# A change to a kernel

A Trainium2 kernel in raw Bass. Each change is traced through the code before it is run; then its result is given, and at the end why.

## The inputs

From the reference program:

~~~python
kernel_name = 'mk_prb_d2_jaxref_r4_43e25d'
~~~

The reference program's inputs, by name, type and shape:

~~~text
L0_attn_x: float32 [2, 2048, 256]
L0_attn_norm1_w: float32 [256]
L0_attn_W_in: float32 [256, 1064]
L0_attn_conv_w: float32 [544, 3]
L0_attn_conv_b: float32 [544]
L0_attn_dt_bias: float32 [8]
L0_attn_A_log: float32 [8]
L0_attn_D: float32 [8]
L0_attn_norm_gate_w: float32 [512]
L0_attn_W_out: float32 [512, 256]
L0_attn_norm2_w: float32 [256]
L0_attn_mlp_w1: float32 [256, 1024]
L0_attn_mlp_b1: float32 [1024]
L0_attn_mlp_w2: float32 [1024, 256]
L0_attn_mlp_b2: float32 [256]
L0_ffn_Wq: float32 [256, 256]
L0_ffn_routers: float32 [255, 256]
L0_ffn_leaf_keys: float32 [256, 256]
L0_ffn_leaf_values: float32 [256, 256]
L0_ffn_Wout_w: float32 [256, 256]
L0_ffn_Wout_b: float32 [256]
L1_attn_in_proj_w: float32 [1156, 256]
L1_attn_conv_w: float32 [640, 1, 4]
L1_attn_conv_b: float32 [640]
L1_attn_dt_bias: float32 [4]
L1_attn_A_log: float32 [4]
L1_attn_D_param: float32 [4]
L1_attn_norm_w: float32 [512]
L1_attn_out_proj_w: float32 [256, 512]
L1_ffn_Wr: float32 [256, 8]
L1_ffn_W1: float32 [8, 256, 1024]
L1_ffn_b1: float32 [8, 1024]
L1_ffn_W2: float32 [8, 1024, 256]
L1_ffn_b2: float32 [8, 256]
~~~

## The kernel

This version passes the check below. Parts that the changes do not touch are left out, as marked.

~~~python
import concourse.bass as bass
from concourse import mybir
from contextlib import ExitStack
P = 128
D = 256
KD = D // P
DI = 512
T = 512
CH = 4
NB, SEQ = 2, 2048
NT = NB * SEQ
STEPS = NT // T
TILES = NT // P
# ... lines 14 to 19 left out
BUNCH = 16
NH1 = 4
NR = NE + NH1
# ... lines 23 to 37 left out
    def __init__(self, sem, per, base=0):
        self.sem, self.per, self.base = sem, per, base
    def wait_ge(self, eng, step, n):
        value = step * self.per + n
        if isinstance(value, int) and value <= 0:
            return
        eng.wait_ge(self.sem, value + self.base if self.base else value)
def counted(signal, per):
    return Signal(signal.sem, per, signal.base + STEPS * signal.per)
class Chain:
    def __init__(self, sem, per, base=0):
# ... lines 49 to 56 left out
    def put(self, ins):
        self.n += 1
        ins.then_inc(self.links.sem, 1)
# ... lines 60 to 63 left out
class Layer:
    def __init__(self, name, taps, state, heads, cpart, tree):
        self.name, self.taps, self.state, self.heads, self.cpart = name, taps, state, heads, cpart
        self.hp = DI // heads
# ... lines 68 to 75 left out
        for c in range(CH):
            if c + 1 < CH:
                order += [f"z{c+1}", f"xt{c+1}"]
            order += [f"inter{c}", f"state{c}"]
# ... lines 80 to 87 left out
def program(nc, d, out):
    ctx = ExitStack()
    with ctx:
        def sb(name, shape, dt=fp32):
            return ctx.enter_context(nc.sbuf_tensor(name, shape, dt))
# ... lines 93 to 99 left out
        def sig(name, per=1):
            return Signal(sem(name), per)
        SC = sb("SC", [P, TILES, NE])
# ... lines 103 to 108 left out
        W = []
# ... lines 110 to 129 left out
        W0BIG = sb("m0big", [P, 3, KD * DI])
# ... lines 131 to 143 left out
        hits = sb("hits", [P, TILES, NE], bf16)
# ... lines 145 to 149 left out
        w1h0 = sb("w1h0", [P, HID], fp32r)
        xb = sb("xb", [P, CH, D])
        xo = sb("xo", [P, CH, D])
        nT = sb("nT", [P, KD, T])
        xp = sb("xp", [P, CH, D])
        h = sb("h", [P, CH, D])
        h2Tl = sb("h2Tl", [P, KD, T], fp32r)
        w1h2 = sb("w1h2", [P, HID // 2], fp32r)
        lT = sb("lT", [P, KD, T])
        routing_pad = sb("routing_pad", [P, D])
        dts = sb("dts", [P, 8, CH * 8])
        ex = sb("ex", [P, 3, CH * 8])
        dtv = sb("dtv", [P, 3, CH * 8])
        mv = sb("mv", [P, CH, 2])
        st6 = sb("st6", [P, CH, 6])
        ve = sb("ve", [P, 2 * CH])
        rs = sb("rs", [P, 2 * CH])
        gs = sb("gs", [P, 2, CH])
        xn = sb("xn", [P, CH, D])
        xin = sb("xin", [P, CH, D])
        hT = sb("hT", [P, KD, T])
        xbuf = sb("xbuf", [P, 5, T + 4])
        u = sb("u", [P, 5, T])
# ... lines 173 to 179 stand in the diff
        E = sb("E", [P, 2, 8 * P])
        Xsb = sb("Xsb", [P, 2, DI])
        Xdt = sb("Xdt", [P, 2, DI])
        Xs = sb("Xs", [P, 2, DI])
        XD = sb("XD", [P, 2, DI])
        Bs = sb("Bs", [P, 2, 64])
        yb = sb("yb", [P, 2, DI])
        junk = sb("junk", [P, DI], bf16)
        ssq = sb("ssq", [P, 2 * CH])
        ry = sb("ry", [P, 2 * CH])
        yT = sb("yT", [P, CH, P])
        lp = sb("lp", [P, 2, CH, LEAVES // 2])
        leaf = sb("leaf", [P, CH, LEAVES])
        h2Th = under("h2Th", [P, KD, T], fp32r)
        h2T = sb("h2T", [P, KD, T])
        w1h3 = under("w1h3", [P, T], fp32r, skip=T)
        tt = sb("tt", [P, 2, T])
        am = sb("am", [P, HB, T])
        UB, CB = (u, am[:, 0:5, :]), (Ct, am[0:64, 5, :])
        lp1 = lp[:, :, :, :].rearrange("p a c n -> p (a c n)")
        EX = lp1[:, 0:384].rearrange("p (j n) -> p j n", j=3)
        DT, WEND, ADT, DA = (lp1[:, 384 + P * k:384 + P * (k + 1)] for k in range(4))
        leaf1 = leaf[:, :, :].rearrange("p c n -> p (c n)")
        SCT, G8, Q8 = leaf1[:, 0:256], leaf1[:, 256:384], leaf1[:, 384:392]
        dAT = E[:, 0, 512:512 + P]
        id4 = tt[:, 0, :]
# ... lines 206 to 211 stand in the diff
        wq, wrT, lvT, woT = (am[:, k, :].rearrange("p (k n) -> p k n", k=KD) for k in range(4))
        nst = sb("nst", [P, 6])
        nmv = sb("nmv", [P, CH, 2])
        nve = sb("nve", [P, CH])
        nrs = sb("nrs", [P, CH])
        sm = sb("sm", [P, 3, CH])
        sx = sb("sx", [P, 2, CH, NE])
        mamba_room.close()
        ctx = outer
        IDX = sb("IDX", [P, NE * 8], u32)
        xg = sb("xg", [P, 2, 4, ROW])
        GE = sb("GE", [P, 2, NE, TILES])
        incl = sb("incl", [P, 2, NE, TILES])
        posx = sb("posx", [P, 2, NE, TILES])
        reset = sb("reset", [P, 2, NE, TILES])
        sel = sb("sel", [P, NE, TILES])
        hif = sb("hif", [P, NE, TILES])
        lof = sb("lof", [P, NE, TILES])
        need = sb("need", [P, NE])
        iotaf = sb("iotaf", [P, P])
        iotab = sb("iotab", [P, P], bf16)
        pidx = sb("pidx", [P, 1])
        tidx = sb("tidx", [P, TILES])
        oh8 = sb("oh8", [P, TILES, 8], bf16)
        OHR = sb("OHR", [P, TILES, 16], bf16)
        OL = sb("OL", [P, 2, BUNCH, P], bf16)
# ... lines 238 to 255 left out
        bank = [ctx.enter_context(nc.psum_tensor(f"bank{k}", [P, 512], fp32)) for k in range(8)]
# ... lines 257 to 269 left out
        dA_d = nc.dram_tensor("dA_d", [2 * STEPS, 2 * NH1 * P], fp32).ap()
# ... lines 271 to 281 left out
        prepped = sem("prepped")
# ... lines 283 to 295 left out
        for L in LAYERS[0:1]:
# ... lines 297 to 317 left out
            s.xc = sig(n + "conv_silu", 6)
# ... lines 319 to 325 left out
            s.S = sig(n + "state_ready", CH + 1)
            s.y0 = sig(n + "y_sum_ready", CH)
            s.yg = sig(n + "y_gated", CH)
            s.ssq = sig(n + "y_squares", CH)
            s.ry = sig(n + "y_rms", CH)
            s.yT = sig(n + "yT_ready", CH)
            s.x2 = sig(n + "mixed", CH)
            sets.append(s)
        s0, s1, n = sets[0], Signals(), "m1_"
        s1.f_full = [sig(n + f"front_full{k}", len(LAYERS[1].front) // 2) for k in range(2)]
        s1.head_full = [sem(n + f"head_full{k}") for k in range(2)]
        s1.hT_loaded = [sig(n + f"hT_loaded{q}", 8) for q in range(2)]
        s1.x_loaded = [sig(n + f"x_loaded{q}", 8) for q in range(2)]
        s1.dA_stored, s1.thr_stored, s1.thr_loaded = (sig(n + name, 16) for name in (
            "decays_stored", "threshold_stored", "threshold_loaded"))
        s1.dA_loaded = [sig(n + f"decays_loaded{half}", 16) for half in range(2)]
        s1.e_in, s1.e_out, s1.a, s1.cum_full, s1.ex, s1.w_end, s1.dA, s1.dAT_full = (counted(x, 1) for x in (
            s0.e_in, s0.e_out, s0.a, s0.cum_full, s0.ex, s0.w_end, s0.r, s0.v))
        s1.sct_full, s1.sct, s1.thr = (sig(n + name) for name in (
            "scoresT_full", "scoresT_ready", "threshold_ready"))
        s1.dAT = counted(s0.hT, 2)
        s1.xb, s1.halo, s1.u, s1.xc = (counted(x, per) for x, per in ((s0.xb, 10), (s0.halo, 5), (s0.u, 5), (s0.xc, 6)))
        s1.yo_full = counted(s0.yo_full, 2 * CH)
        (s1.zs, s1.xsb, s1.xdt, s1.xs, s1.g_full, s1.bs, s1.t1, s1.intra_full, s1.y0, s1.yg, s1.ssq, s1.ry,
# ... lines 350 to 355 stand in the diff
        xn_sig = sig("xn_ready", CH)
        h_sig = sig("h_ready", CH)
        gs_sig = sig("gate_scale_ready", 2)
        tg_sig = sig("gate_tanh", CH)
        leaf_sig = sig("leaves_ready")
        lT_sig = sig("leavesT_ready", 2)
        b_full = [sig(f"back_full{k}", len(LAYERS[0].back) // 2) for k in range(2)]
        sq2 = sig("x2_squares", CH)
        r2_sig = sig("x2_rms")
        h2_sig = sig("h2_ready", CH)
        h2T_sig = sig("h2T_ready", 2)
        h2Tl_sig = sig("h2T_low_ready", 2)
        xb_sig = sig("residual_ready", CH)
        am_sig = sig("up_silu", HB)
        x1_sig = sig("x1_ready", CH)
        rt_sig = sig("router_read", 2)
        nve_sig = sig("next_var", CH)
        nrs_sig = sig("next_rstd", CH)
        xo_sig = sig("next_xn", CH)
        nT_sig = sig("next_xnT", 2)
        smx_sig = sig("router_shifted")
        dtr_sig = sig("next_dt_kept")
        sme_sig = sig("router_exp")
# ... lines 379 to 427 left out
        def front1(eng, kind, n):
            first = 1 if n == 0 else 2 * n
            later = 2 * n + (3 if n + 1 < TILES1 else 2)
            k, count = {"z": (0, first), "xt": (1, first), "inter": (0, later), "state": (1, later)}[kind]
            s1.f_full[k].wait_ge(eng, 0, count if n >= 0 else 0)
            return bank[k]
        def front_reader(s, name):
# ... lines 435 to 437 left out
            return {"dt": (s.v, 1), "gate": (tg_sig, 2 * n + 2),
                    "bc": (s.xb, 2), "x": (s.xb, 2 * (n + 2)), "z": (s.zs, n + 1), "xt": (s.xsb, n + 1),
                    "inter": (s.t1, n + 1), "state": (s.S, n + 2)}[kind]
# ... lines 441 to 459 left out
        def filled(ins, s, L, name):
            ins.then_inc(s.f_full[front_use(L, name)[0]].sem, 1)
        def back_filled(ins, name):
            ins.then_inc(b_full[back_use(name)[0]].sem, 1)
# ... lines 464 to 473 left out
        def _(sp):
            def load(dst, src, s, n=16):
                sp.dma_start(dst, src).then_inc(s, 16)
            def rows(name, n):
# ... lines 478 to 497 left out
            load(w["dtb"][:, :], rows("m0_dtb", LAYERS[0].heads), w_dt)
            load(w["A"][:, :], rows("m0_alog", LAYERS[0].heads), w_dt)
            square_load(w["x"][:, :, :], "m0_wx", w_x)
            load(w["conv"][:, :, :], d["m0_conv"], w_x)
            load(b2[:, 0, :], rows("b2", D), w_x)
            load(b2[:, 1, :], rows("treeb", D), w_x)
            square_load(w["z"][:, :, :], "m0_wz", w_late)
            load(w["D"][:, :], rows("m0_D", LAYERS[0].heads), w_late)
# ... lines 506 to 517 left out
            load(v["dtb"][:, :], rows("m1_dtb", LAYERS[1].heads), w_rest)
            load(v["A"][:, :], rows("m1_alog", LAYERS[1].heads), w_rest)
            load(v["D"][:, :], rows("m1_D", LAYERS[1].heads), w_rest)
# ... lines 521 to 590 left out
            def load_decays(i, half):
                s1.E.wait_ge(sp, i - 1, 2 * half + 2)
                sp.dma_start(dAB[half], dA_d[2 * i + half].partition_broadcast(P)).then_inc(s1.dA_loaded[half].sem, 16)
# ... lines 594 to 638 left out
        def _(pool):
# ... lines 640 to 659 left out
            def xrows(L, s, i, c):
# ... lines 661 to 663 left out
                if c >= 2:
                    front_wait(pool, L, s, i, f"state{c-2}")
                else:
                    front_wait(pool, L, s, i - 1, f"state{c+2}")
                x3 = Xsb[:, q, :].rearrange("p (h e) -> p h e", h=nh)
                g.tensor_tensor(Xs[:, q, :].rearrange("p (h e) -> p h e", h=nh), x3,
# ... lines 670 to 675 left out
            def y_rms(L, s, i, c, ch):
# ... lines 677 to 679 left out
                ch.put(g.tensor_scalar(ry[:, c:c + 1], ssq[:, c:c + 1], 1.0 / DI, 1e-5, ALU.mult, ALU.add))
# ... lines 681 to 689 left out
            def back_rms(b, ch):
                sq2.wait_ge(pool, b, CH)
                h2_sig.wait_ge(pool, b, 0)
                part = slice(CH, 2 * CH)
# ... lines 694 to 731 left out
            def step0(f, b, n):
                L, s = LAYERS[0], sets[0]
                if b is not None:
                    h2_sig.wait_ge(pool, b, CH)
                    if f is not None:
                        s.xc.wait_ge(pool, f, 6)
# ... lines 738 to 767 left out
            def xrows1(i, c):
                q, n = c % 2, CH * i + c
                hd = slice(NH1 * n, NH1 * (n + 1))
                s1.xsb.wait_ge(pool, i, c + 1)
                s1.w_end.wait_ge(pool, 0, 1)
                front1(pool, "state", n - 2)
                x3 = Xsb[:, q, :].rearrange("p (h e) -> p h e", h=NH1)
                g.tensor_tensor(Xs[:, q, :].rearrange("p (h e) -> p h e", h=NH1), x3,
                                WEND[:, hd].unsqueeze(2).to_broadcast([P, NH1, P]), ALU.mult).then_inc(s1.xs.sem, 1)
# ... lines 777 to 781 left out
            def y_rms1(i, c):
                s1.ssq.wait_ge(pool, i, c + 1)
                s1.x2.wait_ge(pool, i, c - 3)
                g.tensor_scalar(ry[:, c:c + 1], ssq[:, c:c + 1], 1.0 / DI, 1e-5, ALU.mult, ALU.add
# ... lines 786 to 792 left out
            g.iota(tidx[:, :], pattern=[[1, TILES]], base=0, channel_multiplier=0,
# ... lines 794 to 845 left out
        def _(act):
# ... lines 847 to 864 left out
            def conv_silu(L, s, i, j):
                blk = (j - 1) % 5
                s.u.wait_ge(act, i, j + 1)
                if j == 0:
                    n, cp = L.state, L.cpart
                    a.activation(s.Ct_buf[0:n, :], s.u_buf[cp:cp + n, 4, :], ACT.Silu).then_inc(s.xc.sem, 1)
                    a.activation(s.u_buf[0:n, 4, :], s.u_buf[0:n, 4, :], ACT.Silu).then_inc(s.xc.sem, 1)
                else:
                    a.activation(s.u_buf[:, blk, :], s.u_buf[:, blk, :], ACT.Silu).then_inc(s.xc.sem, 1)
# ... lines 874 to 893 left out
            def chunk(L, s, i, c):
# ... lines 895 to 897 left out
                a.activation(zs[:, q, :], p[:, :], ACT.Silu).then_inc(s.zs.sem, 1)
# ... lines 899 to 920 left out
            def up(b, k):
                p = back_wait(act, b, f"up{k}")
                back_wait(act, b - 1, "down3")
                a.activation(am[:, k, :], p[:, :], ACT.Silu, bias=b1[:, k:k + 1]).then_inc(am_sig.sem, 1)
# ... lines 925 to 996 left out
            with act.Fori(2, STEPS - 1) as i:
                step0(i, i - 1, i + 1)
            step0(STEPS - 1, STEPS - 2, None)
            step0(None, STEPS - 1, None)
            act.drain().then_inc(phase, 1)
            act.wait_ge(phase, 5)
            def raw1(i, j):
                blk, n = (j - 1) % 5, 5 * i + j
                p = bank[2 + n % 2]
                act.wait_ge(s1.head_full[n % 2], n // 2 + 1)
                if j == 0:
                    front1(act, "xt", CH * (i - 1) - 1)
                    front1(act, "inter", CH * (i - 1) - 1)
                    s1.g_full.wait_ge(act, i - 2, CH)
                ub, w = UB[i % 2], W[1]["conv"]
                a.activation(ub[:, blk, :], p[:, :], ACT.Identity, bias=w[:, blk, 4:5],
                             scale=w[:, blk, 3:4]).then_inc(s1.xb.sem, 1)
                s1.halo.wait_ge(act, i - 1, j + 1)
                a.activation(xbuf[:, blk, 3:3 + T], p[:, :], ACT.Copy).then_inc(s1.xb.sem, 1)
            def silu1(i, j):
                blk = (j - 1) % 5
                ub, cb = UB[i % 2], CB[i % 2]
# ... lines 1019 to 1025 stand in the diff
                q, n = c % 2, CH * i + c
                p = front1(act, "z", n)
                s1.yg.wait_ge(act, i, c - 1)
                a.activation(zs[:, q, :], p[:, :], ACT.Silu).then_inc(s1.zs.sem, 1)
                p = front1(act, "xt", n)
                s1.xs.wait_ge(act, i, c - 1)
                s1.y0.wait_ge(act, i, c - 1)
                a.activation(Xsb[:, q, :], p[:, :], ACT.Copy).then_inc(s1.xsb.sem, 1)
                s1.intra_full.wait_ge(act, i, c - 1)
                for k in range(NH1):
                    ins = a.activation(Xdt[:, q, P * k:P * (k + 1)], p[:, P * k:P * (k + 1)], ACT.Copy,
                                       scale=DT[:, NH1 * n + k:NH1 * n + k + 1])
                ins.then_inc(s1.xdt.sem, 1)
            def inter_read(i, c):
                q, n = c % 2, CH * i + c
                p = front1(act, "inter", n)
                s1.yo_full.wait_ge(act, i, 2 * (c - 2) + 1)
                s1.ssq.wait_ge(act, i, c - 1)
                for k in range(NH1):
                    ins = a.activation(yb[:, q, P * k:P * (k + 1)], p[:, P * k:P * (k + 1)], ACT.Copy,
                                       scale=EX[:, 0, NH1 * n + k:NH1 * n + k + 1])
                ins.then_inc(s1.t1.sem, 1)
            def square1(i, c):
# ... lines 1049 to 1055 left out
            def high_w1(e, m):
                w1_loaded.wait_ge(act, e, 16)
                up_full.wait_ge(act, 2 * e - 1, 2 * m + 2)
                sl = slice(2 * m * P, 2 * (m + 1) * P)
                a.activation(w1h[:, :, sl], ws1[:, :, sl], ACT.Copy).then_inc(w1_high.sem, 1)
            def high_w2(e, m):
                w2_loaded.wait_ge(act, e, 16)
                down_full.wait_ge(act, 2 * e - 1, 2 * m + 2)
                sl = slice(2 * m, 2 * (m + 1))
                a.activation(w2h[:, sl, :], ws2[:, sl, :], ACT.Copy).then_inc(w2_high.sem, 1)
# ... lines 1066 to 1077 left out
            a.activation(EX, SEG[:, 0:3 * P].rearrange("p (j n) -> p j n", j=3), ACT.Exp).then_inc(s1.ex.sem, 1)
# ... lines 1079 to 1153 left out
        def _(dve):
            v = nc.vector
            count = 0
            def scale(out_, factor):
                nonlocal count
                v.tensor_scalar(out_, out_, factor, None, ALU.mult, ALU.bypass).then_inc(prepped, 1)
# ... lines 1160 to 1163 left out
            v.memset(S[:, :], 0.0).then_inc(prepped, 1)
            v.memset(Ct[:, :], 0.0).then_inc(prepped, 1)
            v.memset(xbuf[:, :, 0:4], 0.0).then_inc(prepped, 1)
            v.memset(Bs[:, :, :], 0.0).then_inc(prepped, 1)
# ... lines 1168 to 1182 left out
            def fused_weights():
# ... lines 1184 to 1186 left out
                for k in range(KD):
                    v.tensor_copy(wg[:, k, :], BACK[k][:, 0:LEAVES]).then_inc(prepped, 1)
                    v.tensor_tensor(wv[:, k, :], BACK[k][:, LEAVES:2 * LEAVES], b2[:, 0, :], ALU.add).then_inc(prepped, 1)
                    count += 2
                assert count == PREPPED_FUSED, count
                dve.wait_ge(prepped, PREPPED_FUSED)
                v.tensor_copy(ID0.rearrange("p (h t) -> p h t", h=4),
                              ident[:, :].unsqueeze(1).to_broadcast([P, 4, P])).then_inc(own, 1)
            def late_weights():
# ... lines 1196 to 1200 left out
                dve.wait_ge(prepped, PREPPED_FIRST)
            def rest_of_weights():
                nonlocal count
                dve.wait_ge(w_rest, 16 * W_REST)
                for k in range(KD):
                    for a in range(2):
                        v.tensor_scalar(W1H[k][a], w1[:, k, a * HID // 2:(a + 1) * HID // 2], n2w[:, k:k + 1], None,
                                        ALU.mult, ALU.bypass).then_inc(prepped, 1)
                        count += 1
                dve.wait_ge(prepped, count)
                for k in range(KD):
                    for a in range(2):
                        v.scalar_tensor_tensor(out=W1L[k][a], in0=w1[:, k, a * HID // 2:(a + 1) * HID // 2],
                                               scalar=n2w[:, k:k + 1], in1=W1H[k][a], op0=ALU.mult,
                                               op1=ALU.subtract).then_inc(prepped, 1)
# ... lines 1216 to 1249 left out
            def conv(L, s, i, j, ch):
# ... lines 1251 to 1253 left out
                for k in range(L.taps - 1):
                    if k:
                        ch.see(dve)
                    ins = v.scalar_tensor_tensor(out=s.u_buf[:, blk, :], in0=xbuf[:, blk, k:k + T],
                                                 scalar=w[:, blk, k:k + 1], in1=s.u_buf[:, blk, :], op0=ALU.mult,
                                                 op1=ALU.add)
                    if k < L.taps - 2:
                        ch.put(ins)
                    else:
                        ins.then_inc(s.u.sem, 1)
# ... lines 1264 to 1276 left out
            def softplus(L, s, i, ch):
                n, w = CH * L.heads, W[LAYERS.index(L)]
                x, _, ratio, square, series, positive, log_decay = (dts[:, k, 0:n] for k in range(7))
                def op(ins):
                    ch.put(ins)
                    ch.see(dve)
# ... lines 1283 to 1298 left out
            def start(L, s, i):
# ... lines 1300 to 1304 left out
                s.S.wait_ge(dve, i, 0)
                v.tensor_scalar(S[:, :], S[:, :], flags[0:64, bass.ds(i, 1)], None,
                                ALU.mult).then_inc(s.S.sem, 1)
# ... lines 1308 to 1331 left out
            def chunk(L, s, i, c, ch):
                q, nh, hp = c % 2, L.heads, L.hp
                s.g_full.wait_ge(dve, i, c + 1)
                if c >= 2:
                    front_wait(dve, L, s, i, f"state{c-2}")
                else:
                    front_wait(dve, L, s, i - 1, f"state{c+2}")
                v.tensor_copy(Bs[:, q, 0:L.state], BTP0[q][:, 0:L.state]).then_inc(s.bs.sem, 1)
# ... lines 1340 to 1353 left out
            def sums(L, s, i, c, ch):
                q, nh, hp, n = c % 2, L.heads, L.hp, 64
                ex3 = s.ex_buf[:, :, c * nh:(c + 1) * nh]
                p = front_wait(dve, L, s, i, f"inter{c}")
# ... lines 1358 to 1367 left out
                s.S.wait_ge(dve, i, c + 1)
                s3 = S[:, :].rearrange("p (h e) -> p h e", h=nh)
# ... lines 1370 to 1376 left out
                p = front_wait(dve, L, s, i, f"state{c}")
                v.tensor_tensor(S[:, :], S[:, :], p[0:n, :], ALU.add).then_inc(s.S.sem, 1)
# ... lines 1379 to 1492 left out
                    v.tensor_tensor(SC[:, bass.ts(b, CH), :], sx[:, 1, :, :],
                                    sm[:, 2, :].unsqueeze(2).to_broadcast([P, CH, NE]),
                                    ALU.mult).then_inc(sc_sig.sem, 1)
                    dveb.end()
            v.memset(dAT0[:, 0:1], 0.0).then_inc(own, 1)
            norm(0)
            dt_weights()
            layer_norm(LAYERS[0], sets[0], 0, x_weights)
            fused_weights()
            late_weights()
            dve.wait_ge(own, 2)
            dt_raw(LAYERS[0], sets[0], 0)
            dt_steps(LAYERS[0], sets[0], 0)
            step0(1, 0, None)
            step0(2, 1, 0)
            with dve.Fori(2, STEPS - 1) as i:
                step0(i + 1, i, i - 1)
            step0(None, STEPS - 1, STEPS - 2)
            rest_of_mixer()
            step0(None, None, STEPS - 1)
            dve.drain().then_inc(phase, 1)
            dve.wait_ge(phase, 5)
            dve1.begin(0)
# ... lines 1516 to 1522 stand in the diff
                v.memset(bits[:, j:j + 1], j + 1).then_inc(prepped, 1)
                v.memset(bitsf[:, j:j + 1], float(j + 1)).then_inc(prepped, 1)
            v.memset(dAT[:, 0:1], 0.0).then_inc(s1.dAT.sem, 1)
            v.tensor_copy(b2s[:, :, :].rearrange("p q n -> p (q n)").rearrange("p (a n) -> p a n", n=64),
                          ident[0:64, 64:P].unsqueeze(1).to_broadcast([64, 8, 64])).then_inc(bias_steps.sem, 1)
            x, e, ratio, square, series, positive, log_decay = L1T
            dtr_sig.wait_ge(dve, STEPS, 0)
            op(v.tensor_tensor(x.rearrange("p (t h) -> p t h", h=NH1), RT[:, :, :],
                               W[1]["dtb"][:, :].unsqueeze(1).to_broadcast([P, TILES, NH1]), ALU.add))
            v.scalar_tensor_tensor(out=e, in0=x, scalar=-1.0, in1=x, op0=ALU.mult, op1=ALU.min
                                   ).then_inc(s1.e_in.sem, 1)
            v.tensor_copy(id4.rearrange("p (h t) -> p h t", h=NH1),
                          ident[:, :].unsqueeze(1).to_broadcast([P, NH1, P])).then_inc(prepped, 1)
            op(v.tensor_reduce(Q8, ident[:, :].rearrange("p (a b) -> p b a", b=NE), AXX, ALU.add))
            v.tensor_copy(G8.rearrange("p (a b) -> p a b", b=NE),
                          Q8.unsqueeze(1).to_broadcast([P, P // NE, NE])).then_inc(prepped, 1)
            s1.e_out.wait_ge(dve, 0, 1)
            op(v.tensor_scalar(square, e, 2.0, None, ALU.add))
            op(v.reciprocal(series, square))
            op(v.tensor_tensor(ratio, e, series, ALU.mult))
            op(v.tensor_tensor(square, ratio, ratio, ALU.mult))
            op(v.tensor_scalar(series, square, 1.0 / 17, None, ALU.mult))
# ... lines 1545 to 1550 left out
            op(v.tensor_tensor(log_decay.rearrange("p (t h) -> p t h", h=NH1), DT.rearrange("p (t h) -> p t h", h=NH1),
                               W[1]["A"][:, :].unsqueeze(1).to_broadcast([P, TILES, NH1]), ALU.mult))
# ... lines 1553 to 1556 left out
            dve.wait_ge(prepped, PREPPED + 11)
            def count(n):
# ... lines 1559 to 1565 left out
                for j in range(3):
                    ins = v.tensor_scalar(hits1, SCT, cand[:, j:j + 1].bitcast(fp32), 0.0, ALU.is_ge, ALU.add,
                                          accum_out=cnt[:, j:j + 1])
                    if j < 2:
                        op(ins)
                    else:
                        ins.then_inc(cnt_sig.sem, 1)
            def threshold(n):
# ... lines 1574 to 1580 left out
                else:
                    op(v.tensor_scalar(okm[:, 0:3], CNT, float(CAP), -1.0, ALU.is_ge, ALU.mult))
                    for j, bit in enumerate((1, 3, 1)):
                        ins = v.scalar_tensor_tensor(out=thr1[:, :], in0=okm[:, j:j + 1], scalar=bit << (28 - 2 * n),
                                                     in1=thr1[:, :], op0=ALU.bitwise_and, op1=ALU.bitwise_xor)
                        if n == 14 and j == 2:
                            ins.then_inc(s1.thr.sem, 1)
                        else:
                            op(ins)
                if n < 14:
                    count(n + 1)
            def above():
                s1.thr_loaded.wait_ge(dve, 0, 16)
                sc = SC[:, :, :].rearrange("p t e -> p e t")
                thrb = thr[:, :].bitcast(fp32).unsqueeze(2).to_broadcast([P, NE, TILES])
# ... lines 1596 to 1608 left out
            def ranks():
                dve.wait_ge(pre_read, 1)
                op(v.tensor_tensor(posx[:, :, :, :], posx[:, :, :, :], GE[:, :, :, :], ALU.subtract))
                op(v.tensor_scalar(need[:, :], incl[:, 0, :, TILES - 1], -1.0, float(CAP), ALU.mult, ALU.add))
                needb = need[:, :].unsqueeze(2).to_broadcast([P, NE, TILES])
# ... lines 1614 to 1627 left out
            def high_onehots(e):
                idx_full.wait_ge(dve, e, 0)
                op(v.tensor_tensor(oh8[:, :, :], hif[:, e, :].unsqueeze(2).to_broadcast([P, TILES, 8]),
                                   iotaf[:, 0:8].unsqueeze(1).to_broadcast([P, TILES, 8]), ALU.is_equal))
                op(v.tensor_scalar(OHR[:, :, 0:8], oh8[:, :, :], pidx[:, 0:1], None, ALU.mult))
                op(v.tensor_tensor(OHR[:, :, 8:16], oh8[:, :, :], tidx[:, :].unsqueeze(2).to_broadcast([P, TILES, 8]),
                                   ALU.mult))
            def onehot(e, k):
                if k == 0:
                    dve.wait_ge(iotas, 6)
                ins = v.tensor_scalar(OL[:, k // BUNCH, k % BUNCH, :], iotab[:, :], lof[:, e, k:k + 1], None,
                                      ALU.is_equal)
                if k % BUNCH == BUNCH - 1:
                    ins.then_inc(ol_ready.sem, 1)
# ... lines 1642 to 1646 left out
            def conv1(i, j):
                blk, ub, w = (j - 1) % 5, UB[i % 2], W[1]["conv"]
                s1.xb.wait_ge(dve, i, 2 * (j + 1))
                for k in range(3):
                    ins = v.scalar_tensor_tensor(out=ub[:, blk, :], in0=xbuf[:, blk, k:k + T],
                                                 scalar=w[:, blk, k:k + 1], in1=ub[:, blk, :], op0=ALU.mult,
                                                 op1=ALU.add)
                    if k < 2:
                        op(ins)
                    else:
                        ins.then_inc(s1.u.sem, 1)
# ... lines 1658 to 1662 left out
            def chunk1(i, c):
                q, n, half = c % 2, CH * i + c, c // 2
                s1.g_full.wait_ge(dve, i, c + 1)
                if c != 1 and i < 5:
                    threshold(3 * i + c - (c > 0))
                front1(dve, "state", n - 2)
                v.tensor_copy(Bs[:, q, :], BTP[:, 0:64]).then_inc(s1.bs.sem, 1)
                s1.dA_loaded[half].wait_ge(dve, i, 16)
                s1.intra_full.wait_ge(dve, i, c - 1)
                v.tensor_tensor_scan(E[:, q, 0:512], dAB[half][:, 512 * q:512 * (q + 1)], id4, 0.0, ALU.mult,
                                     ALU.add).then_inc(s1.E.sem, 1)
                s1.E.wait_ge(dve, i, c + 1)
                e3 = E[:, q, 0:512].rearrange("p (h t) -> p h t", h=NH1)
                v.tensor_tensor(e3, e3, GP.unsqueeze(1).to_broadcast([P, NH1, P]), ALU.mult).then_inc(s1.M.sem, 1)
            def sums1(i, c):
                q, n = c % 2, CH * i + c
                s1.t1.wait_ge(dve, i, c + 1)
                for k in range(NH1):
                    sl = slice(P * k, P * (k + 1))
                    ins = v.scalar_tensor_tensor(out=yb[:, q, sl], in0=Xsb[:, q, sl], scalar=W[1]["D"][:, k:k + 1],
                                                 in1=yb[:, q, sl], op0=ALU.mult, op1=ALU.add)
                op(ins)
                s1.intra_full.wait_ge(dve, i, c + 1)
                v.tensor_tensor(yb[:, q, :], yb[:, q, :], INTRA[:, :], ALU.add).then_inc(s1.y0.sem, 1)
                if n + 1 == CH * STEPS:
                    return
# ... lines 1689 to 1701 stand in the diff
                s1.ry.wait_ge(dve, i, c + 1)
                out_stored[c].wait_ge(dve, i - 1, 16)
                s1.x_loaded[i % 2].wait_ge(dve, i, 16 - 8 * (i % 2))
                v.scalar_tensor_tensor(out=x2[:, c, :], in0=YO2[c % 2][:, 0:D], scalar=ry[:, c:c + 1],
                                       in1=(xin, xn)[i % 2][:, c, :],
                                       op0=ALU.mult, op1=ALU.add).then_inc(s1.x2.sem, 1)
            def low_tokens(u):
                for k in range(KD):
                    xt_high.wait_ge(dve, u, k + 1)
                    v.tensor_tensor(xTl[:, k, :], bank[k][:, :], xTh[:, k, :],
                                    ALU.subtract).then_inc(xt_low.sem, 1)
            def low_w1(e, m):
                w1_high.wait_ge(dve, e, m + 1)
                sl = slice(2 * m * P, 2 * (m + 1) * P)
                v.tensor_tensor(w1l[:, :, sl], ws1[:, :, sl], w1h[:, :, sl], ALU.subtract).then_inc(w1_low.sem, 1)
            def low_w2(e, m):
                w2_high.wait_ge(dve, e, m + 1)
                sl = slice(2 * m, 2 * (m + 1))
                v.tensor_tensor(w2l[:, sl, :], ws2[:, sl, :], w2h[:, sl, :], ALU.subtract).then_inc(w2_low.sem, 1)
# ... lines 1721 to 1726 stand in the diff
            chunk1(0, 0)
            for n in range(TILES1):
                i, c = divmod(n, CH)
                following = i + 1 < STEPS
                if n + 1 < TILES1:
                    chunk1(*divmod(n + 1, CH))
                sums1(i, c)
                if following and c < 2:
                    conv1(i + 1, 3 * c)
                    conv1(i + 1, 3 * c + 1)
                if n:
                    mixed1(*divmod(n - 1, CH))
                if following and c == 0:
                    conv1(i + 1, 2)
                if n == 7:
                    bias_steps.wait_ge(dve, 0, 3)
                    v.tensor_tensor(b2s[32:32 + NE, :, :], b2f[:, :].unsqueeze(1).to_broadcast([NE, 2, D]),
                                    b2s[0:NE, :, :], ALU.subtract).then_inc(bias_steps.sem, 1)
                elif n == 22:
                    above()
                elif n == 23:
                    prefixes()
                elif n == 24:
# ... lines 1750 to 1755 left out
                elif n in (27, 28):
                    for k in range(TILES // 2):
                        onehot(0, TILES // 2 * (n - 27) + k)
# ... lines 1759 to 1814 left out
        def _(pe):
            t = nc.tensor
            def mm(out_, lhsT, rhs, first=True, last=True):
                return t.matmul(out_, lhsT, rhs, start=first, stop=last)
            pe.wait_ge(w_fuse, 16 * W_FUSE)
            for k in range(KD):
                sl = slice(k * P, (k + 1) * P)
                for j in range(KD):
                    mm(BACK[k][:, 0:LEAVES], wq[:, j, sl], wrT[:, j, :], j == 0, j == KD - 1)
                for j in range(KD):
                    last = mm(BACK[k][:, LEAVES:2 * LEAVES], lvT[:, j, sl], woT[:, j, :], j == 0, j == KD - 1)
            last.then_inc(fused_full, 1)
            pe.wait_ge(consts, 9 + NB + 1)
            def cols(c):
                return slice(c * P, (c + 1) * P)
            def dt_proj(L, s, i):
                w, n = W[LAYERS.index(L)], L.heads
                p = open_front(pe, L, s, i, "dt")
                for c in range(CH):
                    for k in range(KD):
                        last = mm(p[:, c * n:(c + 1) * n], s.hT_buf[:, k, cols(c)], w["dt"][:, k, :], k == 0,
                                  k == 1)
                filled(last, s, L, "dt")
            def in_proj(L, s, i, j):
                w, name = W[LAYERS.index(L)], L.blocks[j]
                p = open_front(pe, L, s, i, name)
                for k in range(KD):
                    lhsT = w["bc"][:, k, :] if j == 0 else w["x"][:, k, cols(j - 1)]
                    last = mm(p[:, :], lhsT, s.hT_buf[:, k, :], k == 0, k == 1)
                filled(last, s, L, name)
            def decay_log_sums(L, s, i):
# ... lines 1846 to 1848 left out
                for j, mat in enumerate((triU, strL, ones)):
                    mm(CUM[:, 32 * j:32 * j + m], mat[:, :], s.dtv_buf[:, 1, 0:m])
# ... lines 1851 to 1855 left out
            def rows_turned(L, s, i):
                for k in range(KD):
                    p = open_front(pe, L, s, i, f"hT{k}")
                    for c in range(CH):
                        if k == 0:
                            h_sig.wait_ge(pe, i, c + 1)
                        last = t.transpose(p[:, cols(c)], h[:, c, cols(k)], ident[:, :])
                    filled(last, s, L, f"hT{k}")
            def gates(L, s, i):
                for g in range(2):
                    p = open_front(pe, L, s, i, f"gate{g}")
                    for c in range(2):
                        for k in range(KD):
                            last = mm(p[:, c * LEAVES:(c + 1) * LEAVES], s.hT_buf[:, k, cols(2 * g + c)],
                                      wg[:, k, :], k == 0, k == 1)
                    filled(last, s, L, f"gate{g}")
            def chunk(L, s, i, c):
# ... lines 1873 to 1875 left out
                for k in range(KD):
                    last = mm(p[:, :], s.hT_buf[:, k, cols(c)], w["z"][:, k, :], k == 0, k == 1)
                filled(last, s, L, f"z{c}")
                if c == 0:
                    s.xc.wait_ge(pe, i, 6)
                p = open_front(pe, L, s, i, f"xt{c}")
                for k in range(CH):
                    last = t.transpose(p[:, cols(k)], s.u_buf[:, k, cols(c)], ident[:, :])
                filled(last, s, L, f"xt{c}")
                n = L.state
# ... lines 1886 to 1889 left out
                mm(GP0[q], s.u_buf[0:n, 4, cols(c)], s.Ct_buf[0:n, cols(c)])
                t.transpose(BTP0[q][:, 0:n], s.u_buf[0:n, 4, cols(c)], ident[0:n, 0:n]).then_inc(s.g_full.sem, 1)
            def recur(L, s, i, c):
                q, hp = c % 2, L.hp
                p = open_front(pe, L, s, i, f"inter{c}")
                s.S.wait_ge(pe, i, c + 1)
                filled(mm(p[:, :], s.Ct_buf[:, cols(c)], S[:, :]), s, L, f"inter{c}")
                p = open_front(pe, L, s, i, f"state{c}")
                s.bs.wait_ge(pe, i, c + 1)
                s.xs.wait_ge(pe, i, c + 1)
                filled(mm(p[0:64, :], Bs[:, q, :], Xs[:, q, :]), s, L, f"state{c}")
                s.y0.wait_ge(pe, i, c)
                s.xdt.wait_ge(pe, i, c + 1)
                for j in range(L.heads):
                    if j % 4 == 0:
                        s.M.wait_ge(pe, i, c * L.segs + j // 4 + 1)
                    last = mm(INTRA[:, j * hp:(j + 1) * hp], E0[c][:, j * P:(j + 1) * P],
                              Xdt[:, q, j * hp:(j + 1) * hp])
                last.then_inc(s.intra_full.sem, 1)
            def y_turned(L, s, i, c):
                s.yg.wait_ge(pe, i, c + 1)
                s.x2.wait_ge(pe, i, c)
                for k in range(CH):
                    last = t.transpose(YO[:, cols(k)], yb[:, c % 2, cols(k)], ident[:, :])
                last.then_inc(s.yo_full.sem, 1)
            def project(L, s, i, c):
                w = W[LAYERS.index(L)]
                s.yT.wait_ge(pe, i, c + 1)
                for k in range(CH):
                    last = mm(YO[:, 0:D], yT[:, k, :], w["out"][:, k, :], k == 0, k == CH - 1)
                last.then_inc(s.yo_full.sem, 1)
            def up(b, j):
# ... lines 1922 to 1924 left out
                for k in range(KD):
                    high, low = W1H[k][a][:, cols(n)], W1L[k][a][:, cols(n)]
                    mm(p[:, :], high, h2Th[:, k, :], k == 0, False)
                    mm(p[:, :], high, h2Tl[:, k, :], False, False)
                    last = mm(p[:, :], low, h2Th[:, k, :], False, k == KD - 1)
                back_filled(last, f"up{j}")
            def turned(b, name, src, ready, rows):
                ready.wait_ge(pe, b, rows)
                for k in range(KD):
                    p = open_back(pe, b, f"{name}{k}")
                    for c in range(CH):
                        last = t.transpose(p[:, cols(c)], src[:, c, cols(k)], ident[:, :])
                    back_filled(last, f"{name}{k}")
            def down(b, c, first, last):
                p = open_back(pe, b, f"down{c}") if first == 0 else BACK[back_use(f"down{c}")[0]]
                parts = [(lT, wv, k) for k in range(KD)] + [(am, w2, k) for k in range(HB)]
                for n in range(first, last):
                    x, w, k = parts[n]
                    ins = mm(p[:, 0:D], x[:, k, cols(c)], w[:, k, :], n == 0, n == len(parts) - 1)
                if last == len(parts):
                    back_filled(ins, f"down{c}")
            def step0(f, b, n):
# ... lines 1947 to 1956 left out
                if b is not None:
                    if isinstance(b, int) and b == 0:
                        pe.wait_ge(prepped, PREPPED_UP)
# ... lines 1960 to 1997 left out
                if b is not None:
                    for g in range(2):
                        p = open_back(pe, b, f"nT{g}")
                        xo_sig.wait_ge(pe, b, 2 * g + 2)
                        for k in range(KD):
                            for c in range(2):
                                last = t.transpose(p[:, (2 * k + c) * P:(2 * k + c + 1) * P],
                                                   xo[:, 2 * g + c, cols(k)], ident[:, :])
# ... lines 2006 to 2008 left out
                if b is not None:
                    for g in range(2):
                        p = open_back(pe, b, f"rt{g}")
                        nT_sig.wait_ge(pe, b, g + 1)
                        for c in range(2):
                            for k in range(KD):
                                last = mm(p[:, c * NR:(c + 1) * NR], nT[:, k, cols(2 * g + c)], wr[:, k, :],
# ... lines 2016 to 2018 left out
            pe.wait_ge(prepped, PREPPED_DT)
            dt_of(LAYERS[0], sets[0], 0)
            in_proj(LAYERS[0], sets[0], 0, 0)
            pe.wait_ge(prepped, PREPPED_X)
            in_proj(LAYERS[0], sets[0], 0, 1)
            pe.wait_ge(prepped, PREPPED_FIRST)
# ... lines 2025 to 2032 left out
            def in_proj1(i, j):
# ... lines 2034 to 2041 left out
                for k in range(KD):
                    lhsT = w["bc"][:, k, :] if j == 0 else w["x"][:, k, cols(j - 1)]
                    last = mm(p[:, :], lhsT, (hT, h2T)[i % 2][:, k, :], k == 0, k == 1)
                last.then_inc(s1.head_full[n % 2], 1)
            def open1(kind, n):
                if kind in ("z", "xt") and n >= 2:
                    (s1.t1, s1.S)[kind == "xt"].wait_ge(pe, 0, n - 1)
                elif kind in ("z", "xt"):
                    (s1.zs, s1.xdt)[kind == "xt"].wait_ge(pe, 0, n)
                else:
                    (s1.zs, s1.xdt)[kind == "state"].wait_ge(pe, 0, min(n + 2, TILES1))
                    if n + 1 == TILES1:
                        (s1.t1, s1.S)[kind == "state"].wait_ge(pe, 0, n)
                return bank[0 if kind in ("z", "inter") else 1]
            def filled1(ins, kind):
                ins.then_inc(s1.f_full[0 if kind in ("z", "inter") else 1].sem, 1)
            def chunk1(i, c):
                ub, cb, n = UB[i % 2], CB[i % 2], CH * i + c
                p = open1("z", n)
                for k in range(KD):
                    last = mm(p[:, :], (hT, h2T)[i % 2][:, k, cols(c)], W[1]["z"][:, k, :], k == 0, k == 1)
                filled1(last, "z")
                if c == 0:
                    s1.xc.wait_ge(pe, i, 6)
                p = open1("xt", n)
                for k in range(CH):
                    last = t.transpose(p[:, cols(k)], ub[:, k, cols(c)], ident[:, :])
                filled1(last, "xt")
                s1.bs.wait_ge(pe, i, c)
                s1.M.wait_ge(pe, i, c)
                if c != 1 and i < 5:
                    cnt_sig.wait_ge(pe, 3 * i + c - (c > 0), 1)
                    mm(CNT, G8, cnt[:, 0:3])
# ... lines 2075 to 2088 stand in the diff
                s1.xdt.wait_ge(pe, i, c + 1)
                s1.M.wait_ge(pe, i, c + 1)
                for k in range(NH1):
                    last = mm(INTRA[:, cols(k)], E[:, q, cols(k)], Xdt[:, q, cols(k)])
                last.then_inc(s1.intra_full.sem, 1)
            def y_turned1(i, c):
                s1.yg.wait_ge(pe, i, c + 1)
                s1.x2.wait_ge(pe, i, c - 1)
                for k in range(CH):
                    last = t.transpose(YO2[c % 2][:, cols(k)], yb[:, c % 2, cols(k)], ident[:, :])
                last.then_inc(s1.yo_full.sem, 1)
            def project1(i, c):
                s1.yT.wait_ge(pe, i, c + 1)
                for k in range(CH):
                    last = mm(YO2[c % 2][:, 0:D], yT[:, k, :], W[1]["out"][:, k, :], k == 0, k == CH - 1)
                last.then_inc(s1.yo_full.sem, 1)
            def slots(e, b):
                ol_ready.wait_ge(pe, 2 * e + b, 1)
                for k in range(BUNCH * b, BUNCH * (b + 1)):
                    last = mm(SLOTS[min(e, 1)], OL[:, b, k % BUNCH, :], OHR[:, k, :], k == 0, k == TILES - 1)
                if b:
                    last.then_inc(idx_full.sem, 1)
            sc_sig.wait_ge(pe, STEPS, 0)
            for k in range(2):
                last = t.transpose(YO[:, cols(k)], SC[:, 16 * k:16 * (k + 1), :].rearrange("p t e -> p (t e)"),
# ... lines 2114 to 2118 left out
            for j, mat in enumerate((triU, strL, ones)):
                last = mm(SEG[:, cols(j)], mat[:, :], ADT)
# ... lines 2121 to 2126 left out
            for n in range(TILES1):
# ... lines 2128 to 2142 left out
                if n == 23:
# ... lines 2144 to 2146 left out
                    mm(bank[2][:, :], triU[:, :], ge).then_inc(pre_full, 1)
                    mm(bank[3][:, :], ones[:, :], ge).then_inc(pre_full, 1)
# ... lines 2149 to 2153 left out
            def tokens(u):
                gathered[u % 2].wait_ge(pe, u // 2, 64)
                for k in range(KD):
                    gelu_sig.wait_ge(pe, u - 1, HB - 1 + k)
                    for c in range(4):
                        last = t.transpose(bank[k][:, cols(c)], xg[:, u % 2, c, cols(k)], ident[:, :])
# ... lines 2160 to 2166 left out
            def up(u, j):
# ... lines 2168 to 2174 left out
                for k in range(KD):
                    for n, (w, x) in enumerate(parts((w1h, xTh), (w1l, xTl))):
                        last = mm(bank[j % 2][:, :], w[:, k, cols(j)], x[:, k, :],
                                  k == 0 and n == 0, k == KD - 1 and n == 2)
                last.then_inc(up_full.sem, 1)
            def down(u, k):
                e = u // 2
                if k == 0:
                    bias_steps.wait_ge(pe, 0, 4)
                    ye_sig.wait_ge(pe, u - 1, 4)
                    for half in range(2):
                        mm(bank[2 + half][:, :], b2sel[:, e, :], b2s[:, :, :].rearrange("p q n -> p (q n)"),
# ... lines 2187 to 2190 left out
                for c in range(4):
                    for n, (x, w) in enumerate(parts((amh, w2h), (aml, w2l))):
                        last = mm(bank[2 + c // 2][:, (c % 2) * D:(c % 2 + 1) * D], x[:, k % 4, cols(c)],
# ... lines 2194 to 2209 left out
def kernel(**inputs):
# ... lines 2211 to 2215 left out
    def spread(a, rows, width):
        o = np.zeros((width,) + a.shape[1:], a.dtype)
        for at, lo, hi in rows:
# ... lines 2219 to 2225 left out
    cb = {"m0": arr("L0_attn_conv_b"), "m1": arr("L1_attn_conv_b")}
    for L, pre in zip(LAYERS, ("L0_attn_", "L1_attn_")):
        n, w = L.name, win[L.name]
        s, at = L.state, 2 * DI
        place = [(0, 0, s), (L.cpart, s, 2 * s)]
        h[n + "_wz"] = w[:, 0:DI]
        h[n + "_wx"] = w[:, DI:at]
        h[n + "_wbc"] = spread(w[:, at:at + 2 * s].T, place, P).T
        h[n + "_wdt"] = w[:, at + 2 * s:]
        taps = np.concatenate([cw[n], cb[n][:, None]], axis=1)
        taps = np.concatenate([taps[0:DI], spread(taps[DI:], place, P)], axis=0)
# ... lines 2237 to 2263 left out
~~~

## The check

Each version is built for the chip and then run in the instruction-level simulator with its race detector on. The run must end, and the outputs must be finite and agree with the reference within bounds. A version can fail by a data race, a semaphore race, a deadlock, NaN or inf, wrong values, a read of memory that it has not written, or a refusal by the build. The simulator fills memory that was never written with NaN and refuses most reads of bytes that still belong to an earlier tile.

## Change 1, to the kernel above

~~~diff
--- before.py
+++ after.py
@@ -173,7 +173,8 @@
         Ct = sb("Ct", [64, T])
         RT = sb("RT", [P, TILES, NH1])
         rtb = sb("rtb", [P, CH, NR])
-        S = sb("S", [64, DI])
+        SS = sb("S", [P, DI])
+        S, S1 = SS[0:64, :], SS[:, 0:2 * P]
         zs = sb("zs", [P, 2, DI])
         dA0b = sb("dA0b", [P, 8 * P])
         dAT0 = sb("dAT0", [CH * 8, P])
@@ -206,6 +207,7 @@
         dAB = [W0BIG[:, half, :] for half in range(2)]
         hits1 = hits[:, :, :].rearrange("p t e -> p (t e)")
         L1T = [dA0b[:, P * k:P * (k + 1)] for k in range(7)]
+        EXS = dA0b[:, 7 * P:7 * P + 2 * TILES]
         E0 = tuple((dA0b[:, :], E[:, 0, :], E[:, 1, :])[c % 3] for c in range(CH))
         W1H = ((w1h0[:, 0:HID // 2], w1h0[:, HID // 2:]), (w1h2[:, :], w1h3[:, :]))
         W1L = tuple(tuple(w1l0[:, k, a * HID // 2:(a + 1) * HID // 2] for a in range(2)) for k in range(KD))
@@ -350,6 +352,7 @@
          s1.yT, s1.x2, s1.S) = (counted(x, CH) for x in (
             s0.zs, s0.xsb, s0.xdt, s0.xs, s0.g_full, s0.bs, s0.t1, s0.intra_full, s0.y0, s0.yg, s0.ssq, s0.ry,
             s0.yT, s0.x2, s0.S))
+        s1.half = sig(n + "inter_half", CH)
         s1.E, s1.M, s1.rv = (sig(n + name, CH) for name in ("decays", "mask_ready", "y_var"))
         mv_sig = sig("var_ready")
         rs_sig = sig("rstd_ready")
@@ -1019,7 +1022,8 @@
                 s1.u.wait_ge(act, i, j + 1)
                 if j == 0:
                     a.activation(cb[0:64, :], ub[64:P, 4, :], ACT.Silu).then_inc(s1.xc.sem, 1)
-                    a.activation(ub[0:64, 4, :], ub[0:64, 4, :], ACT.Silu).then_inc(s1.xc.sem, 1)
+                    s1.xc.wait_ge(act, i, 1)
+                    a.activation(ub[:, 4, :], ub[:, 4, :], ACT.Silu).then_inc(s1.xc.sem, 1)
                 else:
                     a.activation(ub[:, blk, :], ub[:, blk, :], ACT.Silu).then_inc(s1.xc.sem, 1)
             def chunk1(i, c):
@@ -1516,7 +1520,7 @@
             def op(ins):
                 dve1.put(ins)
                 dve1.see(dve)
-            v.memset(S[:, :], 0.0).then_inc(prepped, 1)
+            v.memset(SS[:, :], 0.0).then_inc(prepped, 1)
             v.memset(xbuf[:, :, 0:4], 0.0).then_inc(prepped, 1)
             v.memset(thrf[:, :], 0.0).then_inc(prepped, 1)
             for j in range(3):
@@ -1689,13 +1693,13 @@
                 p = front1(dve, "state", n)
                 s1.S.wait_ge(dve, i, c)
                 if (n + 1) % (CH * STEPS // NB) == 0:
-                    v.memset(S[:, :], 0.0).then_inc(s1.S.sem, 1)
+                    v.memset(S1, 0.0).then_inc(s1.S.sem, 1)
                     return
-                for k in range(NH1):
+                for k in range(NH1 // 2):
                     sl = slice(P * k, P * (k + 1))
-                    ins = v.scalar_tensor_tensor(out=S[:, sl], in0=S[:, sl],
-                                                 scalar=EX[0:64, 2, NH1 * n + k:NH1 * n + k + 1],
-                                                 in1=p[0:64, sl], op0=ALU.mult, op1=ALU.add)
+                    ins = v.scalar_tensor_tensor(out=S1[:, sl], in0=S1[:, sl],
+                                                 scalar=EXS[:, 2 * n + k:2 * n + k + 1],
+                                                 in1=p[:, sl], op0=ALU.mult, op1=ALU.add)
                 ins.then_inc(s1.S.sem, 1)
             def mixed1(i, c):
                 s1.yo_full.wait_ge(dve, i, 2 * c + 2)
@@ -1721,6 +1725,10 @@
             conv1(0, 0)
             s1.ex.wait_ge(dve, 0, 1)
             v.tensor_tensor(WEND, DT, EX[:, 1, :], ALU.mult).then_inc(s1.w_end.sem, 1)
+            for half in range(2):
+                rows = slice(64 * half, 64 * (half + 1))
+                op(v.tensor_copy(EXS[rows, :].rearrange("p (t k) -> p t k", k=2),
+                                 EX[rows, 2, :].rearrange("p (t h) -> p t h", h=NH1)[:, :, 2 * half:2 * half + 2]))
             for j in range(1, 5):
                 conv1(0, j)
             count(0)
@@ -2075,14 +2083,17 @@
                 mm(GP, ub[0:64, 4, cols(c)], cb[0:64, cols(c)])
                 t.transpose(BTP[:, 0:64], ub[0:64, 4, cols(c)], ident[0:64, 0:64]).then_inc(s1.g_full.sem, 1)
             def recur1(i, c):
-                cb, n = CB[i % 2], CH * i + c
+                ub, cb, n = UB[i % 2], CB[i % 2], CH * i + c
                 s1.bs.wait_ge(pe, i, c + 1)
                 s1.S.wait_ge(pe, i, c)
                 p = open1("inter", n)
-                filled1(mm(p[:, :], cb[:, cols(c)], S[:, :]), "inter")
+                mm(p[:, 0:2 * P], cb[0:64, cols(c)], S1[0:64, :]).then_inc(s1.half.sem, 1)
                 s1.xs.wait_ge(pe, i, c + 1)
-                p = open1("state", n)
-                filled1(mm(p[0:64, :], Bs[:, c % 2, :], Xs[:, c % 2, :]), "state")
+                r = open1("state", n)
+                mm(r[0:64, 0:2 * P], Bs[:, c % 2, :], Xs[:, c % 2, 0:2 * P])
+                filled1(mm(r[64:P, 0:2 * P], Bs[:, c % 2, :], Xs[:, c % 2, 2 * P:4 * P]), "state")
+                s1.half.wait_ge(pe, i, c + 1)
+                filled1(mm(p[:, 2 * P:4 * P], ub[64:P, 4, cols(c)], S1[64:P, :]), "inter")
             def intra1(i, c):
                 q = c % 2
                 s1.y0.wait_ge(pe, i, c)
~~~

### Trace

1. The hunks in order.
 - Buffers: `S` becomes `SS` [P, DI], with the view `S = SS[0:64, :]` for layer 0 and `S1 = SS[:, 0:2 * P]` for layer 1.
 - `EXS = dA0b[:, 7 * P:7 * P + 2 * TILES]`, columns 896 to 959 of 1024.
 - New semaphore `s1.half`, CH per step.
 - `silu1`: a wait on `s1.xc`, then block 4 of `ub` on all 128 partitions instead of 64.
 - DVE memset over `SS`.
 - `sums1`: two updates over 128 partitions instead of four over 64, with scalars from `EXS`.
 - DVE prologue: two copies into `EXS`.
 - PE `recur1`: inter split into two K=64 matmuls in bank 0; state split into two M=64 matmuls in bank 1, placed between them.

2. Space and views. `S` [64, 512] fp32 took 2048 bytes on every partition, since fewer partitions still reserve all 128. `SS` takes the same 2048, so no later tile moves. Layer 0 uses `S[:, :]`, which still gives 64 by 512. `EXS` needs 2*32 = 64 columns and ends at 960, inside 1024. `L1T` ends at 896, so the two do not overlap.

3. Head layout. `r[0:64, 0:2P]` receives Bs^T times `Xs[.., 0:2P]`, heads 0 and 1. `r[64:P, 0:2P]` receives columns 2P to 4P, heads 2 and 3. `EXS` rows 0:64 take slice `0:2` of each tile's four decays and rows 64:128 take `2:4`, so `EXS[:, 2n+k]` is head k above and head 2+k below. For n=5, k=1: column 11, heads 1 and 3. EX index 2 comes from the `ones` product, the same on each partition, so reading rows 64:128 is sound. The inter outputs use `S1[0:64]` for columns 0:256 and `S1[64:P]` for 256:512. This matches.

4. Who writes `ub[64:P, 4]` as silu of C? The host's `place` puts C at `cpart`, and the old code already read `ub[64:P, 4, :]` into `cb`. The first activation reads those rows and the second now overwrites them. `s1.xc.wait_ge(act, i, 1)` asks for 6i+1 over the base; step i-1 ended at 6i, so only this step's first activation can meet it. The WAR is ordered. The step still gives 2+4 = 6 increments, and PE waits for 6 at c=0, before any inter of that step.

5. When is `ub[64:P, 4]` overwritten again? `raw1(i, 0)` writes the same parity as step i-2 and waits `front1(act, "inter", CH*(i-1)-1)`. For i=2 that is n=3, count 2*3+3 = 9 on `f_full[0]`. The ninth increment is inter 3 (z0, z1, i0, z2, i1, z3, i2, z4, i3). That increment now sits on the second half, the one reading `ub`, so the wait covers the new read.

6. Legality of the matmuls. Second inter: lhsT `ub[64:P, 4, cols(c)]` and rhs `S1[64:P, :]` both start at partition 64, K=64, output at partition 0, 256 columns. State second half: K=128, M=64, output at partition 64, a legal column tile. Both operands are fp32.

7. Do the two inter halves collide? They come from row tiles 0 and 64 and write bank 0 in the same quadrants. The Trainium skill's PSUM page says that different row tiles may not write one bank at once and that software must order them. The first half increments `s1.half` on its completion; the second waits `half` at 4i+c+1. At n=0 that is 1, at n=17 (i=4, c=1) 18, at n=31 32, each reached by exactly that tile's first half. Closed.

8. Written bits. The second inter matmul has start true and clears the bits of the bank, including the first half's columns. The same page says only bits are cleared, never data, and the first half is already one complete group. In bank 1 the two state matmuls use different quadrants, so neither clears the other's bits; they are different column tiles, which may share a bank. Closed.

9. WAR on `S1`. Formerly inter n came before state n on PE, so state full implied that S had been read. Now the last reader of `S1[64:P]` follows the state matmuls, and `front1(dve, "state", n)` no longer proves it finished. Can DVE update `S1` too early? `sums1` begins with `s1.t1.wait_ge(dve, i, c + 1)`. `t1` is raised in `inter_read` after `front1(act, "inter", n)`, whose count needs the second half. So the update, and the memset at n=15, come after both reads. Closed by the `t1` line.

10. RAW on `S1`. PE waits `s1.S` at 4i+c before the first half; tile n-1's update raised it on the last of two DVE instructions, in the order used before. The initial zeros cover all of `SS`, and the memset still raises `prepped` once, so `PREPPED + 11` is unchanged. PE's order after them comes from `s1.bs.wait_ge(pe, i, c + 1)` in `recur1`, raised by a later DVE copy. At n=15 `S1` is cleared over all 128 partitions and 256 columns, so sequence 2 starts at zero.

11. `EXS` before its first read. The copies follow `s1.ex.wait_ge(dve, 0, 1)`, and each goes through `op`, which puts on the chain and waits. `sums1(0, 0)` comes later on DVE. Layer 0's use of `dA0b` ended before `phase` reached 5. Each copy starts in and out at the same partition. The updates have one SBUF and one PSUM tensor input, so the two-SBUF-input hang does not apply.

12. Deadlock. Inter n now also needs xs n and, through `open1("state", n)`, xdt n+2. xdt n+2 comes from ACT `chunk1` of tile n+1, the same function that raises the zs n+2 that inter already needed. Its waits on yg n, xs n, y0 n and intra_full n are all about tile n-1 or earlier, and its other two are on tile n+1's own z and xt, which PE issues before `recur1` of tile n. Pool's `xrows1` for n waits xsb, w_end and state n-2. y0 n needs t1 n in both versions, so nothing on that route can have come earlier. At n=31 the waits are zs 32, t1 31, xdt 32 and S 31, all met by earlier tiles. No cycle in the printed code.

13. Bank reuse. z n+2 waits t1 n+1, raised after ACT has read both inter halves. xt n+2 waits S n+1, raised after DVE has read `p[:, sl]` on all rows. `Bs` and `Xs` rewrites wait for state n-2, whose increment is on the second state matmul, and the TensorE page says matmuls complete in program order. Closed.

14. Later tiles over the freed room. `mamba_room.close()` lets tiles such as `GE` and `OL` reuse bytes while layer 1 runs. `w1h0` to `routing_pad` are dead by then and precede `dA0b`, `u` and `SS`; the visible routing tiles look sized for them. Where lines 238 to 255 put expert weights, and what gates their loads, is left out, so `dA0b` 896:960 staying live to the end is a remaining risk. The total of semaphores cannot be formed either.

15. No printed line breaks. The riskiest access is DVE's write of `S1[64:P]` against the delayed second inter matmul, closed by `s1.t1.wait_ge(dve, i, c + 1)`. Next is the row-tile pair, closed by `s1.half`. The forecast is a pass, with doubt left for an unseen overlay on `dA0b` and the semaphore total.

Verdict before the run: it passes the check (chance of passing: 77 in 100).

### Result

The version passed the check.

## Why change 1 passed

A near version failed with a data race:

~~~text
PsumBankConflict: PSUM bank conflict (core 0): PE WRITE(bank0) and the earlier PE WRITE(bank0) both use PSUM bank 0, partitions 0-31, and nothing orders them: the earlier instruction is PE instruction #2138 and engine PE is only synchronized with PE instructions through #2131. PSUM collision: two Tensor Engine matmuls from different row tiles (stationary operands at SBUF partitions 0 and 64, tiling mode 64x128) write the same PSUM bank quadrant (partitions 0-127 and 0-127) without ordering. The PE array runs different row tiles of one tiling mode concurrently; on trn2 this is NRT error 1004 (PSUM_COLLISION) at 4 or more fp32 columns per matmul and silently wrong sums at 1-2 columns.
[cut]
~~~

From that version to this one:

~~~diff
--- before.py
+++ after.py
@@ -353,4 +353,5 @@
             s0.zs, s0.xsb, s0.xdt, s0.xs, s0.g_full, s0.bs, s0.t1, s0.intra_full, s0.y0, s0.yg, s0.ssq, s0.ry,
             s0.yT, s0.x2, s0.S))
+        s1.half = sig(n + "inter_half", CH)
         s1.E, s1.M, s1.rv = (sig(n + name, CH) for name in ("decays", "mask_ready", "y_var"))
         mv_sig = sig("var_ready")
@@ -2087,10 +2088,11 @@
                 s1.S.wait_ge(pe, i, c)
                 p = open1("inter", n)
-                mm(p[:, 0:2 * P], cb[0:64, cols(c)], S1[0:64, :])
+                mm(p[:, 0:2 * P], cb[0:64, cols(c)], S1[0:64, :]).then_inc(s1.half.sem, 1)
+                s1.xs.wait_ge(pe, i, c + 1)
+                r = open1("state", n)
+                mm(r[0:64, 0:2 * P], Bs[:, c % 2, :], Xs[:, c % 2, 0:2 * P])
+                filled1(mm(r[64:P, 0:2 * P], Bs[:, c % 2, :], Xs[:, c % 2, 2 * P:4 * P]), "state")
+                s1.half.wait_ge(pe, i, c + 1)
                 filled1(mm(p[:, 2 * P:4 * P], ub[64:P, 4, cols(c)], S1[64:P, :]), "inter")
-                s1.xs.wait_ge(pe, i, c + 1)
-                p = open1("state", n)
-                mm(p[0:64, 0:2 * P], Bs[:, c % 2, :], Xs[:, c % 2, 0:2 * P])
-                filled1(mm(p[64:P, 0:2 * P], Bs[:, c % 2, :], Xs[:, c % 2, 2 * P:4 * P]), "state")
             def intra1(i, c):
                 q = c % 2
~~~

The easiest place to break was `recur1`. The inter product became two K=64 matmuls whose stationary operands start at SBUF partitions 0 (`cb[0:64, cols(c)]`) and 64 (`ub[64:P, 4, cols(c)]`), and both write all partitions of bank 0.

The rule, stated by the message and by the Trainium skill's PSUM page, is that matmuls from different row tiles of one tiling mode may not write one bank quadrant unordered. Their disjoint columns do not help. The array can run such tiles concurrently, so queue order is not enough.

The near version issued the halves back to back with no wait. Its message names a PE write of bank 0 against an earlier PE write, partitions 0 and 64, tiling mode 64x128. The pair is likely the two halves of one tile.

This version puts `.then_inc(s1.half.sem, 1)` on the first half and `s1.half.wait_ge(pe, i, c + 1)` before the second. The state matmuls moved between them write bank 1.

Moving the second half also leaves the read of `S1[64:P, :]` behind the state matmuls. The DVE update of `S1` stays safe because `sums1` opens with `s1.t1.wait_ge(dve, i, c + 1)`. `t1` follows `front1(act, "inter", n)`, whose count now comes from the second half.

On a chip. No chip run of this version is shown, and a pass in the simulator leaves that open.

The trace in hindsight. The forecast was right. Step 7 decided it: it named the row-tile pair in bank 0 and closed it with `s1.half`, and the near version's message confirms that hazard. Its values recount: 1 at n=0, 18 at n=17, 32 at n=31. Step 5's ninth increment also recounts as inter 3.

One statement is false. Step 12 says that the waits at n=31 are all met by earlier tiles, but zs 32 and xdt 32 are raised by ACT's `chunk1` of tile 31 itself; only t1 31 and S 31 come from tile 30. That `chunk1` waits only on counts up to tile 29 and on tile 31's own z and xt, so the conclusion of no cycle stands. Step 9's `t1` argument holds against the code.

Step 14 rested on left-out lines: tiles laid over the freed room, and the semaphore total. The run settles both for the build and the simulator.

To carry over. When a TensorE product is split into matmuls whose stationary operands start at different row tiles of one tiling mode, check that each pair writing one bank quadrant is ordered by a wait or an explicit drain, even where their columns are disjoint; then recheck what the moved increments prove to each reader and overwriter.
